# A change to a kernel

A Trainium2 kernel in raw Bass. Each change is traced through the code before it is run; then its result is given, and at the end why.

## The inputs

From the reference program:

~~~python
kernel_name = 'mk_metaformer_d2_conv_nchw256_r2_ea43e9'
~~~

The reference program's inputs, by name, type and shape:

~~~text
x: float32 [8, 128, 64, 64]
L0_conv_w1: float32 [32, 128]
L0_conv_b1: float32 [32]
L0_conv_bn_gamma: float32 [32]
L0_conv_bn_beta: float32 [32]
L0_conv_bn_mean: float32 [32]
L0_conv_bn_var: float32 [32]
L0_conv_w2: float32 [196, 32]
L0_conv_b2: float32 [196]
L0_ffn_gate_w: float32 [128, 8]
L0_ffn_gate_b: float32 [8]
L0_ffn_w1: float32 [8, 128, 512]
L0_ffn_b1: float32 [8, 512]
L0_ffn_w2: float32 [8, 512, 128]
L0_ffn_b2: float32 [8, 128]
L1_conv_weight: float32 [128, 128, 3, 3]
L1_conv_bias: float32 [128]
L1_ffn_W_gat: float32 [128, 16]
L1_ffn_att_src: float32 [4, 4]
L1_ffn_att_dst: float32 [4, 4]
L1_ffn_b_gat: float32 [16]
L1_ffn_ln_gamma: float32 [16]
L1_ffn_ln_beta: float32 [16]
L1_ffn_W1: float32 [4, 128, 256]
L1_ffn_b1: float32 [4, 256]
L1_ffn_W2: float32 [4, 256, 128]
L1_ffn_b2: float32 [4, 128]
L1_ffn_edge_index: int32 [2, 524288]
~~~

## The kernel

This version passes the check below. Parts that the changes do not touch are left out, as marked.

~~~python
from contextlib import ExitStack
import numpy as np
import concourse.bass as bass
from concourse import mybir
ALU = mybir.AluOpType
ACT = mybir.ActivationFunctionType
AX = mybir.AxisListType
F32 = mybir.dt.float32
BF16 = mybir.dt.bfloat16
I32 = mybir.dt.int32
P = 128
B, H, W = 8, 64, 64
HW = H * W
M = B * HW
TILES = HW // P
# ... lines 16 to 19 left out
GC = P // G
OUT = 5
IN = OUT + KS - 1
# ... lines 23 to 31 left out
FE = NEDGE // P
# ... lines 33 to 86 left out
def involution_and_routing(nc, scattered, x, x1, xb, yb, keep, edges, keys, sign, pick, ident, w):
    gates_all = keep
    with ExitStack() as ctx:
        sb = lambda n, s, d: ctx.enter_context(nc.sbuf_tensor(f"a_{n}", s, d))
# ... lines 91 to 94 left out
        bank = [ctx.enter_context(nc.psum_tensor(f"a_bank{i}", [P, NT], F32)) for i in range(8)]
# ... lines 96 to 125 left out
        lg, ex, eq, oh, cum, pos = (shared[:, n * TILES * E0:(n + 1) * TILES * E0].rearrange(
# ... lines 127 to 130 left out
        mx, se, prb, ix, pt, kept, sl = [T1(n) for n in ("mx", "se", "prb", "ix", "pt", "kept", "sl")]
# ... lines 132 to 169 left out
        chain = sem("chain")
# ... lines 171 to 198 left out
        def _(sp):
            sp.dma_start(xr[:], x[0]).then_inc(raw_loaded, 16)
            for dst, src in ((w1t[:], w["w1t"]), (w2t[0:CR].rearrange("k g t -> k (g t)"), w["w2t"]),
# ... lines 202 to 204 left out
                sp.dma_start(dst, src).then_inc(consts, 16)
# ... lines 206 to 227 left out
        def _(pool):
# ... lines 229 to 252 left out
            def patches(i, a):
                if a >= 2:
                    pool.wait_ge(patch_psum, NX4 * i + (PR * (a - 1) - 1) // 4 + 1)
                rows = xp[:, OUT * a:OUT * a + IN]
                nc.gpsimd.tensor_copy(
                    xq[a % 2].rearrange("p (b r c) -> p b r c", r=IN, c=IN),
                    bass.AP(tensor=rows.tensor, offset=rows.offset,
                            ap=[list(rows.ap[0]), [OUT, PR], [PI, IN], [1, IN]])).then_inc(patch_rows, 1)
            def scatter(i):
# ... lines 262 to 268 left out
                pool.sem_inc(ht_free, 1)
# ... lines 270 to 396 left out
        def _(act):
# ... lines 398 to 408 left out
            def exp(i):
                act.wait_ge(shifted, i + 1)
                nc.scalar.activation(ex[:], lg[:], ACT.Exp).then_inc(exps, 1)
# ... lines 412 to 418 left out
            def sums(i, v):
                a, (b0, b1) = v // 3, cols[v % 3]
                act.wait_ge(sum_psum, NS * i + (v + 1))
                for g in range(G):
                    src = bank[6 + v % 2][GC * g:GC * (g + 1), 0:(b1 - b0) * G * NOUT].rearrange(
                        "p (b g r c) -> p b g r c", g=G, r=OUT, c=OUT)[:, :, g]
                    dst = so[GC * g:GC * (g + 1), OUT * a:OUT * (a + 1), OUT * b0:OUT * b1].rearrange(
                        "p r (b c) -> p b r c", c=OUT)
                    last = nc.scalar.copy(dst, src)
                last.then_inc(sum_act, 1)
# ... lines 429 to 432 left out
            for key, from_ in zip(keys, (edges[1], edges[0])):
                act.dma_start(key[:].bitcast(I32), from_).then_inc(keys_loaded, 16)
# ... lines 435 to 476 left out
        def _(dve):
# ... lines 478 to 496 left out
            nc.vector.tensor_tensor(bn[:, 6:7], bn[:, 0:1], bn[:, 3:4], ALU.subtract).then_inc(bn_chain, 1)
# ... lines 498 to 517 left out
            K = 23
            def routing(i):
                n = [0]
                def link(ins):
                    n[0] += 1
                    ins.then_inc(chain, 1)
                    dve.wait_ge(chain, K * i + n[0])
# ... lines 525 to 532 left out
                nc.vector.tensor_tensor(lg[:], lg[:], by_token(mx), ALU.subtract).then_inc(shifted, 1)
# ... lines 534 to 547 left out
                for e in range(E0):
                    last = nc.vector.tensor_tensor_scan(cum[:, :, e], ex[:, :, e], ex[:, :, e],
# ... lines 550 to 618 left out
def experts(nc, y_stored, xb, yb, v, keys, sign, ident, w):
# ... lines 620 to 622 left out
    with ExitStack() as ctx:
        sb = lambda n, s, d=F32: ctx.enter_context(nc.sbuf_tensor(f"b_{n}", s, d))
# ... lines 625 to 628 left out
        bank = [ctx.enter_context(nc.psum_tensor(f"b_bank{i}", [P, NT], F32)) for i in range(8)]
# ... lines 630 to 787 left out
        def _(dve):
            state = {"stage": 0, "turns": 0}
            def sort_step(z):
# ... lines 791 to 794 left out
                if NETWORK[z][0] == "turn":
                    dve.sem_inc(turn_in, 1)
# ... lines 797 to 800 left out
            for n in range(SLABS):
# ... lines 802 to 813 left out
                nc.vector.tensor_tensor(y[:, n % 2], bank[5 + n % 2][:].rearrange("p (k d) -> p k d", d=P),
                                        b2[:, s].unsqueeze(1).broadcast_to([P, 4, P]), ALU.add).then_inc(y_ready, 1)
# ... lines 816 to 820 left out
NH, NE = 4, 4
HF = NH * NE
ROW = HF + NH
N = M
RES = HF + 2 * NH
BIG = 1e30
# ... lines 827 to 829 left out
def combine_conv_sort(nc, x1, yb, x3, hn, rows, adst, v, ends, endtab, keep, pick, ident, w, edges, buf, sign, begun):
# ... lines 831 to 837 left out
    with ExitStack() as ctx:
        sb = lambda n, s, d=F32: ctx.enter_context(nc.sbuf_tensor(f"c_{n}", s, d))
# ... lines 840 to 843 left out
        ps = lambda n: ctx.enter_context(nc.psum_tensor(f"c_{n}", [P, NT], F32))
# ... lines 845 to 887 left out
        iotas, coded_ready, hot_ready, counted = sem("iotas"), sem("coded_ready"), sem("hot_ready"), sem("counted")
        rank_made, totals, rank_chain, idx_ready = sem("rank_made"), sem("totals"), sem("rank_chain"), sem("idx_ready")
# ... lines 890 to 950 left out
        def _(sp):
# ... lines 952 to 966 left out
            for g in range(FIRST, LAST + 1):
# ... lines 968 to 992 left out
                if g == sort_end:
                    sp.wait_ge(done, 1)
                    sp.dma_start(srcs, other[:].bitcast(I32)).then_inc(keys_stored, 16)
                    sp.wait_ge(done, 2)
                    sp.dma_start(dsts, fin[:].bitcast(I32)).then_inc(keys_stored, 16)
# ... lines 998 to 1011 left out
        def _(pool):
# ... lines 1013 to 1045 left out
            pool.wait_ge(idx_ready, 1)
# ... lines 1047 to 1053 left out
        def _(pe):
# ... lines 1055 to 1089 left out
            def factors(i, q, ready, rstd, emptied, sem_):
                pe.wait_ge(ready, i + 1)
                for c in range(HALF * q, HALF * (q + 1)):
                    bank = take("pm", emptied, LT * i + c + 1)
                    nc.tensor.matmul(bank[:], ident[:, c:c + 1].broadcast_to([P, P]), rstd[:], start=True, stop=True).then_inc(sem_, 1)
# ... lines 1095 to 1097 left out
            for g in range(FIRST, LAST + 1):
                for t in turn_slot.get(g, ()):
                    turn(t)
                if 0 <= g - sort_end - 3 < PORTIONS:
                    for c in range(PART * (g - sort_end - 3), PART * (g - sort_end - 2)):
                        if c % 2 == 0:
                            pe.wait_ge(hot_ready, c // 2 + 1)
# ... lines 1105 to 1135 left out
                if var_t_at(g):
                    if g == 7:
                        pe.wait_ge(idx_ready, 1)
# ... lines 1139 to 1230 left out
        def _(dve):
# ... lines 1232 to 1237 left out
            def weigh(i, q):
# ... lines 1239 to 1245 left out
                nc.vector.tensor_tensor(yg[:], yt[:, t], gate.unsqueeze(2).broadcast_to([P, QT, P]),
# ... lines 1247 to 1257 left out
                nc.vector.copy_predicated(flat(yc[:, t]), flat(mask[:]),
                                          zero[:].broadcast_to([P, QT * P])).then_inc(clean, 1)
                dve.wait_ge(clean, n + 5)
                dve.sem_inc(yc_ready, 1)
            state = {"stage": 0, "turns": 0}
            def sort_step(z):
# ... lines 1264 to 1266 left out
                if NETWORK[z][0] == "turn":
                    dve.sem_inc(turn_in, 1)
# ... lines 1269 to 1277 left out
            def block_rank(j):
                dve.wait_ge(rank_got[j % 2], 16 * TILES * (j // 2 + 1))
                c = slice(j * TILES, (j + 1) * TILES)
                nc.vector.tensor_tensor(near[:, j % 2], near_i[:, j % 2],
                                        node[:, c].unsqueeze(2).broadcast_to([P, TILES, BLOCK]),
# ... lines 1283 to 1291 left out
            nc.vector.tensor_copy(iota[:], mask[:, 0:2].rearrange("p a b -> p (a b)").unsqueeze(2).broadcast_to(
# ... lines 1293 to 1301 left out
            for k in range(2):
                nc.vector.tensor_reduce(wg[:, HF + NH * k:HF + NH * (k + 1)],
                                        prod[:, k].rearrange("p (h e) -> p h e", e=NE), AX.X,
                                        ALU.add).then_inc(setup_v, 1)
            dve.sem_inc(setup_v, 1)
            for g in range(FIRST, LAST + 1):
# ... lines 1308 to 1352 left out
                key = fin[:].bitcast(I32)
                if g == sort_end:
                    dve.wait_ge(stage, state["stage"])
                    nc.vector.tensor_scalar(other[:].bitcast(I32), key, (1 << 15) - 1, None,
# ... lines 1357 to 1373 left out
                if 0 <= g - sort_end - 2 < PORTIONS:
# ... lines 1375 to 1379 left out
                    for c in range(first, first + PART, 2):
                        h = hots[:, c // 2 % 8]
                        low, high = (coded[:, d, c:c + 2].unsqueeze(1) for d in range(2))
                        nc.vector.tensor_tensor(h[:, 0:P], iota[:, 0:P], low.broadcast_to([P, P, 2]), ALU.is_equal)
                        nc.vector.tensor_tensor(h[:, P:], iota[:], high.broadcast_to([P, NHI, 2]),
                                                ALU.is_equal).then_inc(hot_ready, 1)
# ... lines 1386 to 1389 left out
                if g == sort_end + 7:
# ... lines 1391 to 1393 left out
                    linked(nc.vector.tensor_tensor(cum, cum, tot, ALU.subtract))
                    linked(nc.vector.tensor_tensor(cum, cum, pvt[:, 0:NTL], ALU.add))
                    linked(nc.vector.tensor_tensor(cum, cum, counts, ALU.subtract))
                    linked(nc.vector.tensor_scalar(cum, cum, -1.0, 0.0, ALU.add, ALU.max))
                    nc.vector.tensor_scalar(tot, cum, float(BLOCK), None, ALU.mult)
                    nc.vector.tensor_copy(last_i[:, 0:NTL], cum).then_inc(idx_ready, 1)
                    dve.wait_ge(idx_ready, 1)
# ... lines 1401 to 1404 left out
                if g == RANGES:
                    dve.wait_ge(ends_psum, 1)
                    linked(nc.vector.tensor_copy(endc, pvt[:, 0:NTL]))
                    linked(nc.vector.tensor_tensor(counts, endc, frst[:, 0:NTL], ALU.subtract))
# ... lines 1409 to 1418 left out
            assert sort_end + 2 <= LAST
        return sems
def partition_starts(nc, adst, dsts, v, ended):
    with ExitStack() as ctx:
        d0 = ctx.enter_context(nc.sbuf_tensor("v_d0", [P, 1], I32))
        a0 = ctx.enter_context(nc.sbuf_tensor("v_a0", [P, NH], F32))
        loaded, got, fixed = (ctx.enter_context(nc.semaphore(f"v_{n}")) for n in ("loaded", "got", "fixed"))
# ... lines 1426 to 1433 left out
        def _(act):
            for handle in ended:
                act.sem_clear(handle)
        @block.gpsimd
        def _(pool):
            pool.wait_ge(loaded, 16)
            nc.gpsimd.indirect_dma_start(a0[:], None, adst, bass.IndirectOffsetOnAxis(ap=d0[:], axis=0)
                                         ).then_inc(got, 16)
COMP = HF + NH
class Chain:
    def __init__(self, eng, sem, base=0):
        self.eng, self.sem, self.base, self.n = eng, sem, base, 0
    def __call__(self, ins):
        self.n += 1
        ins.then_inc(self.sem, 1)
        self.eng.wait_ge(self.sem, self.base + self.n)
# ... lines 1450 to 1452 left out
def node_tables(nodes):
    flat = nodes[:].rearrange("p z c -> p (z c)")
    cut = NTL * ROW
    return (flat[:, 0:cut].rearrange("p (t c) -> p t c", c=ROW),
            flat[:, cut:cut + NTL * NH].rearrange("p (t c) -> p t c", c=NH))
def edge_states(nc, passed, rows, srcs, cont, v, res, hn, ys, ident, att_src, w, nodes, adst):
    U, XG = 64, 12
    UP = U - XG
    TURNS = FE // (2 * U)
    CHUNKS = 2 * TURNS
    UPB, DNB = 2, 2
    HG, HS, PARTS = 8, NHI // 8, 2
    with ExitStack() as ctx:
        sb = lambda n, s, d=F32: ctx.enter_context(nc.sbuf_tensor(f"e_{n}", s, d))
# ... lines 1467 to 1473 stand in the diff
        lowi, lows = sb("lowi", [P, HG], I32), sb("lows", [P, HG])
        highi, highs = sb("highi", [P, HS], I32), sb("highs", [P, HS])
        table, upper = (nodes[:, z].rearrange("p (g s c) -> p g s c", g=HG, s=HS) for z in range(2))
        pieces = sb("pieces", [P, PARTS, HG, HS, HF], mybir.dt.float32r)
        att = sb("att", [P, HF])
        hot = sb("hot", [P, 2, HG, P], mybir.dt.float32r)
        pick = sb("pick", [P, XG, HS])
        prod = sb("prod", [P, 2, HS, HF])
        aprod = sb("aprod", [P, XG, HF])
        same = sb("same", [P, 2, U])
        vd = sb("vd", [P, 2, U, NH])
        row = sb("row", [P, 2, U, ROW])
        neg = sb("neg", [P, U])
        dst = sb("dst", [P, 1 + U, NH])
        mx = sb("mx", [P, 1 + U, NH])
        score = sb("score", [P, U, NH])
        lrel = sb("lrel", [P, U, NH])
        dx = sb("dx", [P, 2, U, NH])
        weight = sb("weight", [P, U, NH])
        msg = sb("msg", [P, U, NH, NE])
        st = sb("st", [P, 2, U, RES])
        h = sb("h", [P, 2, NT])
        hid = sb("hid", [P, 2, NF1, NT])
        y = sb("y", [P, 2, NE, NT])
        w1 = sb("w1", [P, NE, F1])
        w2 = sb("w2", [P, NE, NF1, P])
        b1 = sb("b1", [P, NE, NF1])
        ex = ps("ex", [P, 2, U, NH])
# ... lines 1502 to 1511 left out
        STEP = NE
        TURN = 2 * STEP
        init = sem("init")
        fload = [sem(f"flags_loaded{s}") for s in range(2)]
        gath = [sem(f"gathered{s}") for s in range(2)]
        idx_ready, slot_free, rows_free = sem("idx_ready"), sem("slot_free"), sem("rows_free")
        coded, code_spread, hot_ready = sem("coded"), sem("code_spread"), sem("hot_ready")
        found_psum, masked, picked = sem("found_psum"), sem("masked"), sem("picked")
        chain, dx_ready, ex_ready, st_ready = sem("chain"), sem("dx_ready"), sem("ex_ready"), sem("states_ready")
        stored = [sem(f"stored{s}") for s in range(2)]
        same_c = cont.rearrange("p (n u) -> n p u", u=U)
        v_c = v.rearrange("(p n u) c -> n p u c", p=P, u=U)
        res_c = res.rearrange("(p n u) c -> n p u c", p=P, u=U)
        table_g = rows.rearrange("(s g l) c -> g l s c", g=HG, l=P)
        block = ctx.enter_context(nc.Block())
        @block.sync
        def _(sp):
            sp.dma_start(allidx[:, 0:FE], srcs).then_inc(listed, 16)
            for g in range(HG):
                sp.dma_start(table[:, g], table_g[g][:, :, 0:HF]).then_inc(tabled, 16)
            for dst, src in ((w1[:], w["w1"].rearrange("e d f -> d e f")),
                             (w2[:], w["w2"].rearrange("e (f p) d -> p e f d", p=P)),
                             (b1[:], w["b1"]), (att[:], att_src.broadcast_to([P, HF]))):
                sp.dma_start(dst, src).then_inc(consts, 16)
            def flags(i, s):
                sp.wait_ge(slot_free, 2 * i + s + 1)
                sp.dma_start(same[:, s], same_c[2 * i + s]).then_inc(fload[s], 16)
                sp.dma_start(vd[:, s], v_c[2 * i + s]).then_inc(fload[s], 16)
# ... lines 1540 to 1542 left out
            for out, from_ in zip(node_tables(nodes), (rows, adst)):
                sp.dma_start(out, from_.rearrange("(t p) c -> p t c", p=P)).then_inc(nodes_loaded, 16)
            with sp.Fori(0, TURNS - 1) as i:
                for s in range(2):
                    flags(i, s)
                for s in range(2):
                    sp.wait_ge(up_psum, NF1 * TURN * i + NF1 * STEP * (s + 1))
                    sp.sem_inc(passed, 1)
                    sp.dma_start(h[:, s], hn[2 * i + 2 + s]).then_inc(h_loaded[s], 16)
            for s in range(2):
                flags(TURNS - 1, s)
            sp.wait_ge(nodes_loaded, 32)
        @block.tensor
        def _(pe):
            def spread_code(k):
                s, j = divmod(k % (2 * XG), XG)
                nc.tensor.matmul(spread[:], code[:, s, j:j + 1].broadcast_to([P, P]), ident[:], start=True,
                                 stop=True).then_inc(code_spread, 1)
            pe.wait_ge(consts, 64)
# ... lines 1562 to 1568 stand in the diff
                    pe.wait_ge(masked, 2 * XG * i + (k + 1))
                    for g in range(HG):
                        for q in range(PARTS):
                            mm = nc.tensor.matmul(found[k % 2][:].rearrange("p s c -> p (s c)"), hot[:, k % 2, g],
                                                  pieces[:, q, g].rearrange("p s c -> p (s c)"),
                                                  start=(g == 0 and q == 0), stop=(g == HG - 1 and q == PARTS - 1))
                    mm.then_inc(found_psum, 1)
                def up(n):
                    s, e = divmod(n, NE)
                    if e == 0:
# ... lines 1579 to 1582 left out
                            pe.wait_ge(up_ready, NF1 * TURN * i + (m - UPB + 1))
                        nc.tensor.matmul(bank[m % UPB][:], w1[:, e, f * P:(f + 1) * P], h[:, s], start=True,
                                         stop=True).then_inc(up_psum, 1)
                def down(n):
                    pe.wait_ge(up_ready, NF1 * TURN * i + NF1 * (n + 1))
                    pe.wait_ge(y_ready, TURN * i + (n + 1))
                    for k in range(K1):
                        t = slice(k * P, (k + 1) * P)
                        for f in range(NF1):
                            mm = nc.tensor.matmul(bank[UPB + n % DNB][:, t], hid[:, n % 2, f, t], w2[:, n % NE, f],
# ... lines 1593 to 1608 stand in the diff
            act.sem_inc(y_ready, DNB)
            for s in range(2):
                act.sem_inc(y_stored[s], 16)
                act.sem_inc(stored[s], 16)
            act.wait_ge(consts, 64)
            def experts_of(i, s):
                def outputs(n):
                    e = n % NE
                    act.wait_ge(down_psum, TURN * i + (n + 1))
                    if e == 0:
                        act.wait_ge(y_stored[s], 16 * i + 16)
                    nc.scalar.activation(y[:, s, e], bank[UPB + n % DNB][:], ACT.Copy).then_inc(y_ready, 1)
                for n in range(s * STEP, (s + 1) * STEP):
                    for f in range(NF1):
                        m = NF1 * n + f
                        act.wait_ge(up_psum, NF1 * TURN * i + (m + 1))
                        nc.scalar.activation(hid[:, n % 2, f], bank[m % UPB][:], ACT.Gelu,
                                             bias=b1[:, n % NE, f:f + 1]).then_inc(up_ready, 1)
# ... lines 1627 to 1631 left out
            def exps_of(i, s):
                act.wait_ge(dx_ready, 2 * i + s + 1)
                nc.scalar.activation(ex[:], dx[:], ACT.Exp)
                nc.scalar.activation(weight[:], dx[:, 1], ACT.Exp).then_inc(ex_ready, 1)
            def states_of(i, s):
                act.wait_ge(st_ready, 2 * i + s + 1)
                act.dma_start(res_c[2 * i + s], st[:, s]).then_inc(stored[s], 16)
            experts_of(0, 0)
            with act.Fori(0, TURNS - 1) as i:
# ... lines 1641 to 1646 left out
            exps_of(TURNS - 1, 0)
            experts_of(TURNS - 1, 1)
            states_of(TURNS - 1, 0)
            exps_of(TURNS - 1, 1)
            states_of(TURNS - 1, 1)
            for s in range(2):
                act.wait_ge(stored[s], 16 * TURNS + 16)
                act.wait_ge(y_stored[s], 16 * TURNS + 16)
        @block.gpsimd
        def _(pool):
# ... lines 1657 to 1673 stand in the diff
            nc.vector.memset(codei[:, :, CHUNKS:], 0)
            nc.vector.memset(st[:, 1], 0.0)
            nc.vector.memset(dst[:, U], 0.0)
            nc.vector.memset(mx[:, U], -BIG).then_inc(init, 1)
            dve.sem_inc(slot_free, 2)
# ... lines 1679 to 1685 stand in the diff
                                    ALU.logical_shift_right).then_inc(init, 1)
            dve.wait_ge(made, 2)
            nc.vector.tensor_copy(lows[:], lowi[:])
            nc.vector.tensor_copy(highs[:], highi[:])
            dve.wait_ge(init, 2)
            nc.vector.tensor_copy(code[:, 0], codei[:, 0, 0]).then_inc(coded, 1)
            dve.wait_ge(coded, 1)
            dve.wait_ge(consts, 64)
            def one_hot(k, first):
                dve.wait_ge(code_spread, first + (k + 1))
                nc.vector.tensor_tensor(hot[:, k % 2], spread[:].unsqueeze(1).broadcast_to([P, HG, P]),
                                        lows[:].unsqueeze(2).broadcast_to([P, HG, P]), ALU.is_equal
                                        ).then_inc(hot_ready, 1)
            one_hot(0, 0)
            dve.wait_ge(tabled, 16 * HG)
            nc.vector.tensor_scalar(upper.bitcast(I32), table.bitcast(I32), -(1 << 12), None,
                                    ALU.bitwise_and).then_inc(pieced, 1)
            dve.wait_ge(pieced, 1)
            nc.vector.tensor_copy(pieces[:, 0], upper).then_inc(pieced, 1)
# ... lines 1705 to 1714 stand in the diff
                    link(nc.vector.tensor_tensor(pick[:], highs[:].unsqueeze(1).broadcast_to([P, XG, HS]),
                                                 high[:].unsqueeze(2).broadcast_to([P, XG, HS]), ALU.is_equal))
                    for j in range(XG):
                        k = XG * s + j
                        dve.wait_ge(found_psum, 2 * XG * i + (k + 1))
                        nc.vector.tensor_tensor(prod[:, k % 2], found[k % 2][:],
                                                pick[:, j].unsqueeze(2).broadcast_to([P, HS, HF]), ALU.mult
                                                ).then_inc(masked, 1)
                        one_hot(k + 2, 2 * XG * i)
                        dve.wait_ge(masked, 2 * XG * i + (k + 3))
                        nc.vector.tensor_reduce(row[:, s, UP + j, 0:HF], prod[:, k % 2].rearrange("p s c -> p c s"),
                                                AX.X, ALU.add).then_inc(picked, 1)
                    dve.wait_ge(picked, 2 * XG * i + XG * (s + 1))
                    link(nc.vector.tensor_tensor(aprod[:], row[:, s, UP:, 0:HF],
# ... lines 1729 to 1772 stand in the diff
        sem = lambda n: ctx.enter_context(nc.semaphore(f"j_{n}"))
        ps = ctx.enter_context(nc.psum_tensor("j_ps", [P, NT], F32))
        pb = ctx.enter_context(nc.psum_tensor("j_pb", [P, NT], F32))
        ends = sb("ends", [P, RES])
        di = sb("di", [P, 3], I32)
        df = sb("df", [P, 3])
        place = sb("place", [P, 1], I32)
        pf = sb("pf", [P, 4])
        first = sb("first", [P, 1], I32)
        x3 = sb("x3", [P, 3, COMP])
        t3 = sb("t3", [COMP, 3, P])
        neg = sb("neg", [COMP, P])
        mc = sb("mc", [COMP, 1 + P])
        xc = sb("xc", [COMP, 1 + P])
        dx = sb("dx", [COMP, 2, P])
        fr = sb("fr", [P, 2, COMP])
        rr = sb("rr", [P, RES])
        gi = sb("gi", [P, 2], I32)
        d2 = sb("d2", [P, 2, COMP])
        new = sb("new", [P, RES])
        mn = sb("mn", [P, COMP])
        made, loaded, chain, asked, got = sem("made"), sem("loaded"), sem("chain"), sem("asked"), sem("got")
# ... lines 1795 to 1805 left out
        def _(pool):
# ... lines 1807 to 1809 left out
            nc.gpsimd.indirect_dma_start(place[:], None, endtab, bass.IndirectOffsetOnAxis(ap=gi[:, 0:1], axis=0)
                                         ).then_inc(got, 16)
            pool.wait_ge(asked, 2)
            nc.gpsimd.indirect_dma_start(rr[:], None, res, bass.IndirectOffsetOnAxis(ap=gi[:, 0:1], axis=0)
                                         ).then_inc(got, 16)
            pool.wait_ge(asked, 3)
            nc.gpsimd.indirect_dma_start(res, bass.IndirectOffsetOnAxis(ap=gi[:, 1:2], axis=0), new[:], None,
# ... lines 1817 to 1819 left out
        def _(pe):
            pe.wait_ge(made, 2)
            pe.wait_ge(exps, 1)
            for k in range(3):
                mm = nc.tensor.transpose(ps[0:COMP, k * P:(k + 1) * P], x3[:, k], ident[:])
            mm.then_inc(turned, 1)
            pe.wait_ge(exps, 3)
            nc.tensor.transpose(pb[:, 0:COMP], xc[:, 0:P], ident[0:COMP, 0:COMP])
            nc.tensor.transpose(pb[:, COMP:2 * COMP], mc[:, 0:P], ident[0:COMP, 0:COMP]).then_inc(turned, 1)
        @block.scalar
        def _(act):
            act.wait_ge(exps, 2)
            nc.scalar.activation(dx[:], dx[:], ACT.Exp).then_inc(exped, 1)
# ... lines 1833 to 1835 left out
        def _(dve):
            link = Chain(dve, chain)
            by_head = lambda a: a.rearrange("p (h e) -> p h e", e=NE)
# ... lines 1839 to 1842 left out
            nc.vector.tensor_copy(x3[:, 0], ends[:, 0:COMP])
            nc.vector.tensor_copy(by_head(x3[:, 1, 0:HF]), ends[:, COMP:].unsqueeze(2).broadcast_to([P, NH, NE]))
            nc.vector.tensor_copy(x3[:, 1, HF:], ends[:, COMP:])
            nc.vector.tensor_copy(x3[:, 2], df[:, 0:1].broadcast_to([P, COMP])).then_inc(exps, 1)
            dve.wait_ge(turned, 1)
            nc.vector.memset(mc[:, 0:1], -BIG)
            nc.vector.memset(xc[:, 0:1], 0.0)
            nc.vector.memset(neg[:, 0:1], 0.0)
            link(nc.vector.tensor_copy(t3[:], ps[0:COMP, 0:3 * P].rearrange("c (k p) -> c k p", k=3)))
            link(nc.vector.tensor_tensor(neg[:, 1:], t3[:, 2, 1:], t3[:, 2, 0:P - 1], ALU.is_equal))
            link(nc.vector.tensor_scalar(neg[:], neg[:], BIG, -BIG, ALU.mult, ALU.add))
            link(nc.vector.tensor_tensor_scan(mc[:, 1:], neg[:], t3[:, 1], -BIG, ALU.add, ALU.max))
            link(nc.vector.tensor_tensor(dx[:, 0], mc[:, 0:P], neg[:], ALU.add))
            link(nc.vector.tensor_tensor(dx[:, 0], dx[:, 0], mc[:, 1:], ALU.subtract))
            nc.vector.tensor_tensor(dx[:, 1], t3[:, 1], mc[:, 1:], ALU.subtract).then_inc(exps, 1)
            dve.wait_ge(exped, 1)
            link(nc.vector.tensor_tensor(dx[:, 1], dx[:, 1], t3[:, 0], ALU.mult))
            nc.vector.tensor_tensor_scan(xc[:, 1:], dx[:, 0], dx[:, 1], 0.0, ALU.mult, ALU.add).then_inc(exps, 1)
# ... lines 1861 to 1865 left out
            link(nc.vector.tensor_tensor(pf[:, 1:2], pf[:, 0:1], pf[:, 1:2], ALU.subtract))
# ... lines 1867 to 1873 left out
            link(nc.vector.tensor_copy(fr[:], pb[:, 0:2 * COMP].rearrange("p (k c) -> p k c", k=2)))
            dve.wait_ge(got, 32)
            nc.vector.tensor_copy(by_head(d2[:, 0, 0:HF]), rr[:, COMP:].unsqueeze(2).broadcast_to([P, NH, NE]))
            link(nc.vector.tensor_copy(d2[:, 0, HF:], rr[:, COMP:]))
            link(nc.vector.tensor_tensor(mn[:], d2[:, 0], fr[:, 1], ALU.max))
            link(nc.vector.tensor_tensor(d2[:, 0], d2[:, 0], mn[:], ALU.subtract))
            nc.vector.tensor_tensor(d2[:, 1], fr[:, 1], mn[:], ALU.subtract).then_inc(exps, 1)
            dve.wait_ge(exped, 2)
            link(nc.vector.tensor_tensor(new[:, 0:COMP], rr[:, 0:COMP], d2[:, 0], ALU.mult))
            link(nc.vector.tensor_tensor(d2[:, 1], d2[:, 1], fr[:, 0], ALU.mult))
            link(nc.vector.tensor_tensor(new[:, 0:COMP], new[:, 0:COMP], d2[:, 1], ALU.add))
            nc.vector.tensor_copy(new[:, COMP:], mn[:, HF:COMP]).then_inc(asked, 1)
def gates_and_output(nc, x3, ys, y, res, nodes, ends, ident, w):
    last_i, _, has = ends
    RING, DEEP, BANKS, LAG = 6, 3, 4, 2
    T = TILES
    with ExitStack() as ctx:
        sb = lambda n, s, d=F32: ctx.enter_context(nc.sbuf_tensor(f"f_{n}", s, d))
        sem = lambda n: ctx.enter_context(nc.semaphore(f"f_{n}"))
        acc = [ctx.enter_context(nc.psum_tensor(f"f_acc{i}", [P, NT], F32)) for i in range(BANKS)]
        bank = [ctx.enter_context(nc.psum_tensor(f"f_bank{i}", [P, NT], F32)) for i in range(2)]
        unit = ctx.enter_context(nc.psum_tensor("f_unit", [P, NT], F32))
        xo = sb("xo", [P, 2, HW])
        ye = sb("ye", [P, RING, NE, NT])
        diag = sb("diag", [P, DEEP, K1 * NE, P])
# ... lines 1899 to 1903 left out
        g = sb("g", [P, B * T, NE])
        st = sb("st", [P, B * T, RES])
        tr, td = node_tables(nodes)
        par = sb("par", [P, 3, HF])
        e4 = sb("e4", [P, NE])
        es, mh, mn, d0, d1, den = (sb(n, [P, T, NH]) for n in ("es", "mh", "mn", "d0", "d1", "den"))
        agg, tmp = sb("agg", [P, T, HF]), sb("tmp", [P, T, HF])
        hb, mean, var, m1, m2, i1 = (sb(n, [P, T]) for n in ("hb", "mean", "var", "m1", "m2", "i1"))
        made, consts, chain, asks, exped = (sem(n) for n in ("made", "consts", "chain", "asks", "exped"))
# ... lines 1913 to 1917 left out
        stored = [sem(f"stored{s}") for s in range(2)]
# ... lines 1919 to 1921 left out
        def _(sp):
            def load(n):
                sp.dma_start(xo[:, n % 2], x3[n]).then_inc(x_loaded[n % 2], 16)
            def store(n):
                sp.wait_ge(out_ready, LT * (n + 1))
                sp.dma_start(y[n], xo[:, n % 2]).then_inc(stored[n % 2], 16)
            sp.dma_start(b2[:], w["b2"]).then_inc(consts, 16)
            for k, n in enumerate(("b_gat", "ln_gamma", "ln_beta")):
                sp.dma_start(par[:, k], w[n].broadcast_to([P, HF])).then_inc(consts, 16)
            for r in range(STEPS):
# ... lines 1932 to 1939 left out
                if t == 3 and n >= 2:
                    sp.wait_ge(stored[n % 2], 16 * (n // 2))
# ... lines 1942 to 1944 left out
            for s in range(2):
                sp.wait_ge(stored[s], 16 * (B // 2))
        @block.gpsimd
        def _(pool):
            nc.gpsimd.iota(e4[:], pattern=[[1, NE]], base=-NE, channel_multiplier=0,
                           allow_small_or_imprecise_dtypes=True).then_inc(made, 1)
            for n in range(B):
                for t in range(n * T, (n + 1) * T):
                    nc.gpsimd.indirect_dma_start(st[:, t], None, res,
                                                 bass.IndirectOffsetOnAxis(ap=last_i[:, t:t + 1], axis=0)
# ... lines 1955 to 1958 left out
        def _(pe):
# ... lines 1960 to 1965 left out
            def share(r):
# ... lines 1967 to 1975 left out
                for k in range(K1):
                    t = slice(k * P, (k + 1) * P)
                    for e in range(NE):
                        mm = nc.tensor.matmul(acc[r % BANKS][:, t], ye[:, r % RING, e, t],
                                              diag[:, r % DEEP, NE * k + e], start=False,
                                              stop=(k == K1 - 1 and e == NE - 1))
# ... lines 1982 to 1988 left out
        def _(act):
            for n in range(B):
# ... lines 1991 to 2002 left out
                for k in range(K1):
                    last = nc.scalar.activation(gt[:, n % 2, k], bank[n % 2][:, 0:P], ACT.Copy, scale=ranks[:, k:k + 1])
                last.then_inc(gates_turned, 1)
        @block.vector
        def _(dve):
            tt, ts = nc.vector.tensor_tensor, nc.vector.tensor_scalar
            heads = lambda a: a.rearrange("p t (h e) -> p t h e", e=NE)
            link = Chain(dve, chain)
            A4, A16 = [P, T, NH], [P, T, HF]
            per_node = lambda a, s=A4: a[:].unsqueeze(2).broadcast_to(s)
            bh = lambda a: a[:].unsqueeze(3).broadcast_to([P, T, NH, NE])
            by_feature = lambda j: par[:, j].unsqueeze(1).broadcast_to(A16)
# ... lines 2015 to 2021 left out
            def node_gates(n):
# ... lines 2023 to 2033 left out
                yield tt(d1[:], es[:], mn[:], ALU.subtract).then_inc(asks, 1)
# ... lines 2035 to 2062 left out
                yield tt(m2[:], m2[:], m1[:], ALU.subtract).then_inc(asks, 1)
# ... lines 2064 to 2084 left out
            nc.vector.tensor_reduce(mine[:], ident[:].rearrange("p (t e) -> p t e", e=NE), AX.X, ALU.add).then_inc(made, 1)
# ... lines 2086 to 2109 left out
def metaformer(nc, x, y, w):
    scratch = lambda n, s, d=F32: nc.dram_tensor(n, s, d, kind="Internal").ap()
# ... lines 2112 to 2115 left out
    rows, adst = scratch("rows_dram", (M, ROW)), scratch("adst_dram", (M, NH))
# ... lines 2117 to 2121 left out
    with ExitStack() as ctx:
        keep = lambda n, s, d: ctx.enter_context(nc.sbuf_tensor(f"keep_{n}", s, d))
        pick = keep("pick", [P, LT, LT], F32)
        made = ctx.enter_context(nc.semaphore("ident_made"))
# ... lines 2126 to 2138 left out
        passed, scattered = (ctx.enter_context(nc.semaphore(n)) for n in ("passed", "scattered"))
        y_stored = [ctx.enter_context(nc.semaphore(f"rows_stored{s}")) for s in range(2)]
        with ExitStack() as sorting:
            keys = [sorting.enter_context(nc.sbuf_tensor(f"keys{z}", [P, FE], F32)) for z in range(2)]
            routing_sems = involution_and_routing(nc, scattered, x, x1, xb, yb, gates0, (w["src"], w["dst"]),
# ... lines 2144 to 2157 left out
def kernel(**inputs):
# ... lines 2159 to 2162 left out
    row = lambda v: v.reshape(1, -1)
# ... lines 2164 to 2189 left out
~~~

## The check

Each version is built for the chip and then run in the instruction-level simulator with its race detector on. The run must end, and the outputs must be finite and agree with the reference within bounds. A version can fail by a data race, a semaphore race, a deadlock, NaN or inf, wrong values, a read of memory that it has not written, or a refusal by the build. The simulator fills memory that was never written with NaN and refuses most reads of bytes that still belong to an earlier tile.

## Change 1, to the kernel above

~~~diff
--- before.py
+++ after.py
@@ -1467,7 +1467,7 @@
         sem = lambda n: ctx.enter_context(nc.semaphore(f"e_{n}"))
         ps = lambda n, s: ctx.enter_context(nc.psum_tensor(f"e_{n}", s, F32))
         allidx = sb("allidx", [P, FE + 2 * U], I32)
-        idx = sb("idx", [P, 2, UP], I32)
+        idx = sb("idx", [P, 2, U], I32)
         codei = sb("codei", [P, 2, CHUNKS + 1, XG], I32)
         code = sb("code", [P, 2, XG])
         high = sb("high", [P, XG])
@@ -1562,7 +1562,7 @@
             pe.wait_ge(coded, 1)
             spread_code(0)
             pe.wait_ge(pieced, 2 * PARTS - 1)
-            with pe.Fori(0, TURNS) as i:
+            def turn_of(i, looked_up):
                 def look_up(k):
                     pe.wait_ge(hot_ready, 2 * XG * i + (k + 1))
                     spread_code(k + 1)
@@ -1593,16 +1593,21 @@
                                                   start=(f == 0), stop=(f == NF1 - 1))
                     mm.then_inc(down_psum, 1)
                 for s in range(2):
-                    for j in range(2):
-                        look_up(XG * s + j)
+                    if s < looked_up:
+                        for j in range(2):
+                            look_up(XG * s + j)
                     up(STEP * s)
                     for n in range(STEP * s, STEP * (s + 1)):
                         if n + 1 < STEP * (s + 1):
                             up(n + 1)
                         down(n)
-                    for j in range(2, XG):
-                        look_up(XG * s + j)
-            pe.wait_ge(hot_ready, XG * CHUNKS + 1)
+                    if s < looked_up:
+                        for j in range(2, XG):
+                            look_up(XG * s + j)
+            with pe.Fori(0, TURNS - 1) as i:
+                turn_of(i, 2)
+            turn_of(TURNS - 1, 1)
+            pe.wait_ge(hot_ready, XG * (CHUNKS - 1) + 1)
             spread_code(1)
         @block.scalar
         def _(act):
@@ -1657,17 +1662,21 @@
             nc.gpsimd.iota(lowi[:], pattern=[[P, HG]], base=0, channel_multiplier=1).then_inc(made, 1)
             nc.gpsimd.iota(highi[:], pattern=[[1, HS]], base=0, channel_multiplier=0).then_inc(made, 1)
             pool.sem_inc(rows_free, 2)
-            with pool.Fori(0, TURNS) as i:
+            def gather(i, s, columns):
+                pool.wait_ge(rows_free, 2 * i + s + 1)
+                pool.wait_ge(idx_ready, 2 * i + s + 1)
+                pool.sem_inc(passed, 1)
+                for u in range(columns):
+                    nc.gpsimd.indirect_dma_start(row[:, s, u], None, rows,
+                                                 bass.IndirectOffsetOnAxis(ap=idx[:, s, u:u + 1], axis=0)
+                                                 ).then_inc(gath[s], 16)
+            with pool.Fori(0, TURNS - 1) as i:
                 for s in range(2):
-                    pool.wait_ge(rows_free, 2 * i + s + 1)
-                    pool.wait_ge(idx_ready, 2 * i + s + 1)
-                    pool.sem_inc(passed, 1)
-                    for u in range(UP):
-                        nc.gpsimd.indirect_dma_start(row[:, s, u], None, rows,
-                                                     bass.IndirectOffsetOnAxis(ap=idx[:, s, u:u + 1], axis=0)
-                                                     ).then_inc(gath[s], 16)
-            for s in range(2):
-                pool.wait_ge(gath[s], 16 * UP * TURNS)
+                    gather(i, s, UP)
+            gather(TURNS - 1, 0, UP)
+            gather(TURNS - 1, 1, U)
+            pool.wait_ge(gath[0], 16 * UP * TURNS)
+            pool.wait_ge(gath[1], 16 * UP * (TURNS - 1) + 16 * U)
         @block.vector
         def _(dve):
             nc.vector.memset(allidx[:, FE:], 0)
@@ -1679,7 +1688,7 @@
             dve.sem_inc(masked, 2)
             dve.wait_ge(listed, 16)
             for s in range(2):
-                nc.vector.tensor_copy(idx[:, s], allidx[:, s * U:s * U + UP]).then_inc(idx_ready, 1)
+                nc.vector.tensor_copy(idx[:, s], allidx[:, s * U:(s + 1) * U]).then_inc(idx_ready, 1)
             looked_up = allidx[:, 0:FE].rearrange("p (n u) -> p n u", u=U)[:, :, UP:]
             nc.vector.tensor_scalar(codei[:, 0, 0:CHUNKS], looked_up, HG * P - 1, None, ALU.bitwise_and)
             nc.vector.tensor_scalar(codei[:, 1, 0:CHUNKS], looked_up, (HG * P).bit_length() - 1, None,
@@ -1705,10 +1714,10 @@
             nc.vector.tensor_tensor(pieces[:, 1], table, upper, ALU.subtract).then_inc(pieced, 1)
             one_hot(1, 0)
             K = 18
-            with dve.Fori(0, TURNS) as i:
-                for s in range(2):
-                    n = 2 * i + s
-                    link = Chain(dve, chain, K * n)
+            def chunk(i, s, looked_up, ended):
+                n = 2 * i + s
+                link = Chain(dve, chain, K * n)
+                if looked_up:
                     link(nc.vector.tensor_copy(code[:, 1 - s], codei[:, 0, bass.ds(n + 1, 1)].rearrange(
                         "p n u -> p (n u)")))
                     link(nc.vector.tensor_copy(high[:], codei[:, 1, bass.ds(n, 1)].rearrange("p n u -> p (n u)")))
@@ -1729,44 +1738,50 @@
                                                  att[:].unsqueeze(1).broadcast_to([P, XG, HF]), ALU.mult))
                     link(nc.vector.tensor_reduce(row[:, s, UP:, HF:],
                                                  aprod[:].rearrange("p u (h e) -> p u h e", e=NE), AX.X, ALU.add))
-                    link(nc.vector.tensor_copy(mx[:, 0], mx[:, U]))
-                    link(nc.vector.tensor_copy(dst[:, 0], dst[:, U]))
-                    dve.wait_ge(fload[s], 32 * i + 32)
-                    link(nc.vector.tensor_scalar(neg[:], same[:, s], BIG, -BIG, ALU.mult, ALU.add))
-                    for h in range(NH):
-                        last = nc.vector.tensor_tensor_scan(dst[:, 1:, h], same[:, s], vd[:, s, :, h],
-                                                            dst[:, 0, h:h + 1], ALU.mult, ALU.add)
-                    link(last)
-                    dve.sem_inc(slot_free, 1)
-                    dve.wait_ge(gath[s], 16 * UP * i + 16 * UP)
-                    nc.vector.tensor_copy(idx[:, s], allidx[:, bass.ds((2 * i + s + 2) * U, UP)]
+                link(nc.vector.tensor_copy(mx[:, 0], mx[:, U]))
+                link(nc.vector.tensor_copy(dst[:, 0], dst[:, U]))
+                dve.wait_ge(fload[s], 32 * i + 32)
+                link(nc.vector.tensor_scalar(neg[:], same[:, s], BIG, -BIG, ALU.mult, ALU.add))
+                for h in range(NH):
+                    last = nc.vector.tensor_tensor_scan(dst[:, 1:, h], same[:, s], vd[:, s, :, h],
+                                                        dst[:, 0, h:h + 1], ALU.mult, ALU.add)
+                link(last)
+                dve.sem_inc(slot_free, 1)
+                dve.wait_ge(gath[s], 16 * UP * i + 16 * (UP if looked_up else U))
+                if not ended:
+                    nc.vector.tensor_copy(idx[:, s], allidx[:, bass.ds((2 * i + s + 2) * U, U)]
                                           ).then_inc(idx_ready, 1)
-                    link(nc.vector.tensor_tensor(score[:], row[:, s, :, HF:], dst[:, 1:], ALU.add))
-                    link(nc.vector.scalar_tensor_tensor(out=lrel[:], in0=score[:], scalar=0.2, in1=score[:],
-                                                        op0=ALU.mult, op1=ALU.max))
-                    for h in range(NH):
-                        last = nc.vector.tensor_tensor_scan(mx[:, 1:, h], neg[:], lrel[:, :, h], mx[:, 0, h:h + 1],
-                                                            ALU.add, ALU.max)
-                    link(last)
-                    link(nc.vector.tensor_tensor(dx[:, 0], mx[:, 0:U], neg[:].unsqueeze(2).broadcast_to([P, U, NH]),
-                                                 ALU.add))
-                    link(nc.vector.tensor_tensor(dx[:, 0], dx[:, 0], mx[:, 1:], ALU.subtract))
-                    link(nc.vector.tensor_tensor(dx[:, 1], lrel[:], mx[:, 1:], ALU.subtract))
-                    dve.sem_inc(dx_ready, 1)
-                    dve.wait_ge(stored[s], 16 * i + 16)
-                    link(nc.vector.tensor_copy(st[:, s, :, COMP:], mx[:, 1:]))
-                    dve.wait_ge(ex_ready, n + 1)
-                    link(nc.vector.tensor_tensor(msg[:], row[:, s, :, 0:HF].rearrange("p u (h e) -> p u h e", e=NE),
-                                                 ex[:, 1].unsqueeze(3).broadcast_to([P, U, NH, NE]), ALU.mult))
-                    dve.sem_inc(rows_free, 1)
-                    for c in range(COMP):
-                        h = c // NE if c < HF else c - HF
-                        add = msg[:, :, c // NE, c % NE] if c < HF else weight[:, :, h]
-                        last = nc.vector.tensor_tensor_scan(st[:, s, :, c], ex[:, 0, :, h], add,
-                                                            st[:, 1 - s, U - 1, c:c + 1], ALU.mult, ALU.add)
-                    link(last)
-                    dve.sem_inc(st_ready, 1)
-                    assert link.n == K, link.n
+                link(nc.vector.tensor_tensor(score[:], row[:, s, :, HF:], dst[:, 1:], ALU.add))
+                link(nc.vector.scalar_tensor_tensor(out=lrel[:], in0=score[:], scalar=0.2, in1=score[:],
+                                                    op0=ALU.mult, op1=ALU.max))
+                for h in range(NH):
+                    last = nc.vector.tensor_tensor_scan(mx[:, 1:, h], neg[:], lrel[:, :, h], mx[:, 0, h:h + 1],
+                                                        ALU.add, ALU.max)
+                link(last)
+                link(nc.vector.tensor_tensor(dx[:, 0], mx[:, 0:U], neg[:].unsqueeze(2).broadcast_to([P, U, NH]),
+                                             ALU.add))
+                link(nc.vector.tensor_tensor(dx[:, 0], dx[:, 0], mx[:, 1:], ALU.subtract))
+                link(nc.vector.tensor_tensor(dx[:, 1], lrel[:], mx[:, 1:], ALU.subtract))
+                dve.sem_inc(dx_ready, 1)
+                dve.wait_ge(stored[s], 16 * i + 16)
+                link(nc.vector.tensor_copy(st[:, s, :, COMP:], mx[:, 1:]))
+                dve.wait_ge(ex_ready, n + 1)
+                link(nc.vector.tensor_tensor(msg[:], row[:, s, :, 0:HF].rearrange("p u (h e) -> p u h e", e=NE),
+                                             ex[:, 1].unsqueeze(3).broadcast_to([P, U, NH, NE]), ALU.mult))
+                dve.sem_inc(rows_free, 1)
+                for c in range(COMP):
+                    h = c // NE if c < HF else c - HF
+                    add = msg[:, :, c // NE, c % NE] if c < HF else weight[:, :, h]
+                    last = nc.vector.tensor_tensor_scan(st[:, s, :, c], ex[:, 0, :, h], add,
+                                                        st[:, 1 - s, U - 1, c:c + 1], ALU.mult, ALU.add)
+                link(last)
+                dve.sem_inc(st_ready, 1)
+                assert link.n == (K if looked_up else K - 5), link.n
+            with dve.Fori(0, TURNS - 1) as i:
+                for s in range(2):
+                    chunk(i, s, True, False)
+            chunk(TURNS - 1, 0, True, True)
+            chunk(TURNS - 1, 1, False, True)
 def join_partitions(nc, res, dsts, endtab, ident):
     with ExitStack() as ctx:
         sb = lambda n, s, d=F32: ctx.enter_context(nc.sbuf_tensor(f"j_{n}", s, d))
~~~

### Trace

1. Hunks in the diff's order.
 - `idx` grows from `[P, 2, UP]` to `[P, 2, U]` int32, that is 52 to 64 columns per slot.
 - PE: the loop body becomes `turn_of(i, looked_up)`. It runs with 2 for TURNS-1 trips and once with 1; look-ups are guarded by `s < looked_up`. The tail becomes `hot_ready >= XG * (CHUNKS - 1) + 1`, then `spread_code(1)`. Touches `hot_ready`, `code_spread`, `masked`, `found_psum`, bank `spread`.
 - Pool: `gather(i, s, columns)`; the last chunk gathers U columns. Touches `row`, `gath`, `rows_free`, `idx_ready`, `passed`.
 - DVE setup: `idx` is filled with U columns.
 - DVE: the body becomes `chunk(i, s, looked_up, ended)`, with the last chunk skipping the look-up and the last two skipping the `idx` refill. Touches `chain`, `gath`, `idx_ready`.

2. `idx` growth: 2*12*4 = 96 bytes per partition more, which is small. Bounds: the refill reads `allidx[:, bass.ds((2 * i + s + 2) * U, U)]`. At the largest loop trip, i = TURNS-2 and s = 1, the start is (2*TURNS-1)*U and the end is 2*TURNS*U. With `TURNS = FE // (2 * U)` that end is FE, inside the written list. The first fill covers columns 0 to 2U, also inside.

3. Does the `idx_ready` count still meet the Pool's waits? Setup gives 2. Looped chunks give 2*(TURNS-1), total 2*TURNS. The Pool's last wait is 2*(TURNS-1)+1+1 = 2*TURNS. The count meets it exactly.

4. Do the gathers of columns 52 to 63 in the last chunk collide with older DVE accesses of `row[:, 1, UP:]`? The Pool waits `rows_free >= 2*TURNS`. The initial 2 plus one per chunk reaches this after chunk 2*TURNS-3, the previous s = 1 chunk, whose increment follows the linked `msg` multiply, and the earlier `picked` and `aprod` accesses are waited for as well. The DVE then waits `gath[1] >= 16*UP*(TURNS-1) + 16*U` before `score`. That is the exact total, and only the full count shows that all the data has landed, as the DMA page of the Trainium skill states. Both Pool end waits agree with this.

5. Chain counts. The guarded part holds five links: the `code` copy, the `high` copy, `pick`, `aprod`, and the reduce into `row`. The rest holds 13: `mx`, `dst`, `neg`, the `dst` scan, `score`, `lrel`, the `mx` scan, two on `dx[:, 0]`, `dx[:, 1]`, the `st` copy, `msg`, and the `st` scan. 18 and 13 satisfy the assert, and the base K*n for the last chunk is K*(CHUNKS-1), reached by 18 links in each earlier chunk.

6. `code_spread` by hand; let L = 2*XG*(TURNS-1) be the base of the last turn, with XG = 12. `spread_code(0)` gives 1, and each `look_up(k)` gives one through `spread_code(k + 1)`. At entry to the last turn the count is L+1. After `look_up(0)` to `look_up(11)` it is L+13. The next increment in PE program order is the tail's `spread_code(1)`, giving L+14.

7. Who needs L+14? In `chunk(TURNS - 1, 0, True, True)`, trip j = 11 has k = 11 and calls `one_hot(k + 2, 2 * XG * i)`, that is `one_hot(13, L)`. Its first line is `dve.wait_ge(code_spread, first + (k + 1))`, so L+14. The j loop runs all XG trips unconditionally, so the DVE cannot leave chunk (TURNS-1, 0) without the tail's spread.

8. What stands before that tail on the PE? After the s = 0 pass come `look_up(2)` to `look_up(11)`, then the s = 1 pass. With `looked_up = 1` it issues no look-up but still runs `up(STEP * s)` and `down(n)` for n = 4 to 7. In the version before, `look_up(12)` and `look_up(13)` opened the s = 1 pass, so L+14 came ahead of the experts. Those two calls are now absent, and the spread has moved behind the experts.

9. Can the s = 1 experts run on the PE without the DVE? `down(4)` waits `pe.wait_ge(up_ready, NF1 * TURN * i + NF1 * (n + 1))`, that is NF1*(TURN*(TURNS-1) + 5). The increments for n = 4 come from `experts_of(TURNS - 1, 1)` on the ScalarE. Its printed order after the loop is `exps_of(TURNS - 1, 0)`, then `experts_of(TURNS - 1, 1)`. The former begins with `act.wait_ge(dx_ready, 2 * i + s + 1)`, that is 2*(TURNS-1)+1.

10. Who raises `dx_ready` to 2*(TURNS-1)+1? Each chunk raises it once, by `dve.sem_inc(dx_ready, 1)` after its `dx` operations. The previous chunks give 2*(TURNS-1), so the needed one belongs to chunk (TURNS-1, 0), and in program order it follows the j loop of step 7. Nothing else printed raises it.

11. The cycle: the DVE waits at `one_hot(13, L)` for `code_spread` L+14. The PE holds that spread behind `down(4)`, which waits for `up_ready`. The ScalarE holds those increments behind `exps_of(TURNS - 1, 0)`, which waits for `dx_ready`. The DVE holds that behind `one_hot(13, L)`. The omitted ScalarE lines 1641 to 1646 lie inside the loop and cannot move the printed calls that follow it. Each engine's waits stall its own stream, so no schedule breaks the ring.

12. Remaining places. The tail's wait `hot_ready >= L+13` would be met by `one_hot(12)` at j = 10, so the tail's number is consistent; only its position matters. Its operand `code[:, 0, 1]` is not rewritten by then, since the last s = 1 chunk skips the copy into `code[:, 0]`, and the one-hot built from it feeds no matmul.

13. Weighing: memory ordering, counts and bounds close. The ring of step 11 is certain on every schedule and is met in the last turn of the edge stage, before any output of the final stage exists. The forecast is a hang among the PE, the ScalarE and the DVE.

Verdict before the run: it deadlocks (chance of passing: 3 in 100).

### Result

The version deadlocked.

~~~text
DeadlockException: Deadlock detected!
simulate(): machine quiescent with 26 timeline(s) still parked — deadlock:
  core 0 I-27763: parked on SemWait { wait: SyncWait { sync_type: semaphore, id: 252, ant_name: Some("e_up_ready"), wait_mode: sem_ge_imm, wait_value: Some(505), wait_reg: None }, receive_overhead_ns: 29 }
  core 0 I-28011: parked on SemWait { wait: SyncWait { sync_type: semaphore, id: 133, ant_name: Some("e_dx_ready"), wait_mode: sem_ge_imm, wait_value: Some(63), wait_reg: None }, receive_overhead_ns: 8 }
  core 0 I-29329: parked on SemWait { wait: SyncWait { sync_type: semaphore, id: 139, ant_name: Some("e_code_spread"), wait_mode: sem_ge_imm, wait_value: Some(758), wait_reg: None }, receive_overhead_ns: 7 }
[cut]
~~~

## Trying a fix

Steps 6 to 11 found this ring: `e_code_spread` 758 is L+14, and `e_dx_ready` 63 is the ScalarE's. The 505 of `e_up_ready` is `up(5)`, one call before step 9's `down(4)`. The spread must precede the second experts. The message is cut.

~~~diff
--- before.py
+++ after.py
@@ -1597,4 +1597,7 @@
                         for j in range(2):
                             look_up(XG * s + j)
+                    else:
+                        pe.wait_ge(hot_ready, XG * (CHUNKS - 1) + 1)
+                        spread_code(1)
                     up(STEP * s)
                     for n in range(STEP * s, STEP * (s + 1)):
@@ -1608,6 +1611,4 @@
                 turn_of(i, 2)
             turn_of(TURNS - 1, 1)
-            pe.wait_ge(hot_ready, XG * (CHUNKS - 1) + 1)
-            spread_code(1)
         @block.scalar
         def _(act):
~~~

The `else` runs only for s = 1 of the last turn. Its wait is met by `one_hot(12)` in trip j = 10, which needs only look-ups already issued, so the spread then frees `one_hot(13)`. That `hot_ready` count also orders the overwrite of `spread` after its last read. The number of spreads is unchanged and no space is added. The remaining risk is a fault in the wider last gather that the deadlock hid, though its counts close. Chance of passing: 92 in 100.

The patched version passed the check.

The run confirms that moving the tail's wait and spread ahead of the s = 1 experts lets every engine finish with outputs within bounds; it does not test the patched version on a chip. The patch cures the fault and keeps all of the change. It gives up only starting those experts before `one_hot(12)`, which the kernel before the change did not do either. The wider last gather passed along with it, not tested alone.

## Why change 1 failed

The rule is in the code: each engine's waits stall its own stream, so an increment that another engine needs has to stand ahead of every wait that can be met only after that engine has received it. A wait for progress which the other engine can make without the increment may stand first, as the wait for `hot_ready` does in the patch. A chip would hang too: the Trainium skill's page on debugging hangs names unsatisfiable semaphore waits as a cause (chip not run).

The trace in hindsight. Steps 7, 8 and 10 decided it and hold. Step 11 is false in one link: "The PE holds that spread behind `down(4)`, which waits for `up_ready`". The order is `up(4)`, `up(5)`, `down(4)`. `up(4)` needs 503 and 504, which the s = 0 experts supply, and the PE stops in `up(5)`. `down(4)` would want 2*(8*31 + 5) = 506 and is never reached. The values NF1 = 2 and TURNS = 32 are read back from the counts in the message. The ring is otherwise the same, since the increment to 505 also comes from `experts_of(TURNS - 1, 1)`. The message settles the doubt whether the omitted ScalarE lines could break it. The tail's 757 in step 12 recounts correctly, and the patched version keeps that number and changes only its position. No second fault showed.

To carry over. When a last loop trip is peeled and some of its calls are dropped, list the increments those calls gave to other engines, and check that any replacement stands ahead of every wait in the same stream that depends on them.
